# A change to a kernel

A Trainium2 kernel in raw Bass. Each change is traced through the code before it is run; then its result is given, and at the end why.

## The inputs

From the reference program:

~~~python
kernel_name = 'mk_xattn_ffn_d1_seqx_r8_4426e5'
~~~

The reference program's inputs, by name, type and shape:

~~~text
x: float32 [64, 128, 128]
ctx_1024: float32 [64, 120, 128]
mask_BxS2_bf0: bool [64, 120]
L0_xattn_Wq: float32 [128, 128]
L0_xattn_bq: float32 [128]
L0_xattn_Wk: float32 [128, 128]
L0_xattn_bk: float32 [128]
L0_xattn_Wv: float32 [128, 128]
L0_xattn_bv: float32 [128]
L0_xattn_Wo: float32 [128, 128]
L0_xattn_bo: float32 [128]
L0_ffn_Wr: float32 [8, 128]
L0_ffn_W1: float32 [8, 128, 512]
L0_ffn_b1: float32 [8, 512]
L0_ffn_W2: float32 [8, 512, 128]
L0_ffn_b2: float32 [8, 128]
~~~

## The kernel

This version passes the check below. Parts that the changes do not touch are left out, as marked.

~~~python
from contextlib import ExitStack
import concourse.bass as bass
from concourse import mybir
F32 = mybir.dt.float32
F32R = mybir.dt.float32r
U32 = mybir.dt.uint32
I32 = mybir.dt.int32
BF16 = mybir.dt.bfloat16
ALU = mybir.AluOpType
ACT = mybir.ActivationFunctionType
AX = mybir.AxisListType
P = 128
MASKED = -float(2**100)
EPS = 1e-5
class At:
    def __init__(self, quad, phase):
        self.quad, self.phase, self.parity = quad, phase, phase % 2
    def __add__(self, k):
        n = self.phase + k
        return At(self.quad + n // 4 if n // 4 else self.quad, n % 4)
    def count(self, each, more=0):
        return self.quad * (4 * each) + (self.phase * each + more)
    def uses(self, each, more=0):
        return self.quad * (2 * each) + (self.phase // 2 * each + each + more)
    def turns(self, each, more=0):
        return self.quad * each + (each + more)
def moe_attention(nc, x, ctx, mask, Wq, bq, Wk, bk, Wv, bv, Wo, bo, Wr, W1, b1, W2, b2, out):
    B, S, D = x.shape
    KL = ctx.shape[1]
    E, _, HID = W1.shape
    H, DH = 16, 8
    G, J = 4, 4
    R = 32
    HI2, MHI, MLO, MSK = 16, 24, 25, 26
    NCH = B // 2
    HC = HID // P
    TB = 512
    NTOK = B * S
    TN = TB // P
    NT = (2 * NTOK + E * (TB - 1)) // TB
    REGION = NTOK + TB
    SPARE = E * REGION
    ROW = D + 4
    NOWHERE = 1 << 20
# ... lines 45 to 49 left out
    with ExitStack() as st:
        sb = lambda name, shape, dt=F32: st.enter_context(nc.sbuf_tensor(name, shape, dt))
        sem = lambda name: st.enter_context(nc.semaphore(name))
        two = lambda name: [sem(f"{name}{k}") for k in range(2)]
        four = lambda name: [sem(f"{name}{k}") for k in range(4)]
        xres = sb("xres", [P, B, D])
        x2s = sb("x2s", [P, N2])
        ctxin = [sb(f"ctxin{k}", [KL, 2, D]) for k in range(2)]
        xn = [sb(f"xn{k}", [P, 2, D]) for k in range(2)]
        rows = [sb(f"rows{k}", [P, 2, 2, ROW]) for k in range(4)]
# ... lines 60 to 62 left out
        part = [sb(f"part{k}", [P, 2 * N2], F32R) for k in range(2)]
        qs = [sb(f"qs{k}", [P, 2, G, S], F32R) for k in range(2)]
        ks = [sb(f"ks{k}", [P, G, K2], F32R) for k in range(2)]
        qb = [sb(f"qb{k}", [P, 2, G, J, S], F32R) for k in range(2)]
        kb = [sb(f"kb{k}", [P, G, J, K2], F32R) for k in range(2)]
        vs_all = [sb(f"vs{k}", [P, 2, H, R]) for k in range(2)]
        vs = [v[0:KL] for v in vs_all]
        NP = 4
        pt_all = [sb(f"pt{k}", [P, J, S]) for k in range(NP)]
        pt = [p[0:KL] for p in pt_all]
        mx = sb("mx", [P, 2, G, J])
        negm = [sb(f"negm{k}", [J * G * 2, 2, S], F32R) for k in range(2)]
        ots = [sb(f"ots{k}", [P, G, S]) for k in range(2)]
        rden = sb("rden", [P, G, J])
        on = sb("on", [P, H, DH])
        onT = sb("onT", [P, S])
        wq3 = [sb(f"wq{k}", [P, G, J, R], F32R) for k in ("hi", "lo")]
# ... lines 80 to 94 stand in the diff
        bob = sb("bob", [P, D])
        ident = sb("ident", [P, P])
        wrT = sb("wrT", [P, E])
        wrraw = sb("wrraw", [E, D])
        stats = sb("stats", [P, 4, 6])
        mv = sb("mv", [P, 4, 2])
        ve = sb("ve", [P, 4])
        nve = sb("nve", [P, 4])
        vbits = sb("vbits", [P, 4], I32)
# ... lines 104 to 116 left out
        before = sb("before", [P, E], BF16)
        tri = sb("tri", [P, P], BF16)
        trif = sb("trif", [P, P])
        ones = sb("ones", [P, P], BF16)
        eidx = sb("eidx", [P, E])
        region = sb("region", [P, E])
# ... lines 123 to 126 left out
        idf = sb("idf", [P, 4])
        zrows = sb("zrows", [P, TN, ROW])
        cnt = sb("cnt", [1, E])
        thr = sb("thr", [1, E, NTOK // TB])
        over = sb("over", [1, E, NTOK // TB])
        cum = [sb(f"cum{k}", [1, E]) for k in range(4)]
        tix = sb("tix", [1, NT, E])
# ... lines 134 to 142 left out
        bsb = sb("bsb", [P, E, HC + 1])
        wsp = sb("wsp", [P, 2, 2, HID], F32R)
        hid = sb("hid", [P, 2, HID])
        braw = hid[0:E * (HC + 1), 0, 0:P]
# ... lines 147 to 149 left out
        flat = lambda t, spec: t[:].rearrange(f"{spec} -> p ({spec[2:]})")
# ... lines 151 to 154 left out
        xTh, xTl = ([kflat[k][:, 4 * HID + i * TB:4 * HID + (i + 1) * TB] for k in range(2)] for i in range(2))
        hhl = flat(qb[0], "p b g j q").rearrange("p (k c t) -> p k c t", k=2, c=HC)
        xrow = [rows[k][:].rearrange("p a b w -> p (a b) w") for k in range(4)]
        yT = flat(ots[0], "p g q")
        yrow = [vs_all[0][:, k].rearrange("p h r -> p (h r)").rearrange("p (n d) -> p n d", n=TN) for k in range(2)]
        NY = 4
        wflat = flat(wsp, "p k w n").bitcast(F32).rearrange("p (k b d) -> p k b d", k=NY, b=TN)
        yin = [pt_all, [wflat[:, k] for k in range(NY)]]
        bank = [st.enter_context(nc.psum_tensor(f"bank{k}", [P, 512], F32)) for k in range(8)]
        wide = bank[0:3]
        scores = bank[3:5]
# ... lines 166 to 179 stand in the diff
        qblk, kblk, mrow = two("qblk"), two("kblk"), two("mrow")
        v_full, v_taken = sem("v_full"), sem("v_taken")
        mx_done, nm_full, nm_split = sem("mx_done"), sem("nm_full"), sem("nm_split")
        b_full, exp_done, pv_done = sem("b_full"), sem("exp_done"), sem("pv_done")
        ot_taken, ott_full, rc_done, on_done = sem("ot_taken"), sem("ott_full"), sem("rc_done"), sem("on_done")
        ont_full, ont_taken, wo_full, x1_done = sem("ont_full"), sem("ont_taken"), sem("wo_full"), sem("x1_done")
        x2t_full, x2t_taken, rl_full, rl_taken = sem("x2t_full"), sem("x2t_taken"), sem("rl_full"), sem("rl_taken")
        top_max, top_sub, top_exp, top_chain, routed = (sem(k) for k in ("top_max", "top_sub", "top_exp", "top_chain", "routed"))
        pos_full, pos_taken, pos_chain, pos_done, hot_done, kept = (
            sem(k) for k in ("pos_full", "pos_taken", "pos_chain", "pos_done", "hot_done", "kept"))
        scat, rows2, ids_done = four("scat"), sem("rows2"), sem("ids_done")
        zrow_done, spare_done, b_in = sem("zrow_done"), sem("spare_done"), sem("b_in")
        wraw_in, wsplit, wsave = sem("wraw_in"), sem("wsplit"), sem("wsave")
        cnt_full, tables, tail_done = sem("cnt_full"), sem("tables"), sem("tail_done")
        x_tile, w1_tile, w2_tile, b_tile, y_out = four("x_tile"), four("w1_tile"), four("w2_tile"), four("b_tile"), four("y_out")
        xt_full, xt_hi, xt_lo, id_done = (sem(k) for k in ("xt_full", "xt_hi", "xt_lo", "id_done"))
        h_full, h_hi, h_val, h_lo = sem("h_full"), sem("h_hi"), sem("h_val"), sem("h_lo")
        yt_full, yt_taken, yr_full, yr_taken = sem("yt_full"), sem("yt_taken"), sem("yr_full"), sem("yr_taken")
        y_in, fin_a, fin_b = [sem(f"y_in{k}") for k in range(4)], sem("fin_a"), sem("fin_b")
        xd = nc.dram_tensor("xd", (SPARE + TB, ROW), F32, kind="Internal").ap()
        yd = nc.dram_tensor("yd", (2 * NTOK, D), F32, kind="Internal").ap()
        wd = nc.dram_tensor("wd", (E, P, 4 * HID), F32R, kind="Internal").ap()
        maskd = nc.dram_tensor("maskd", (B, KL), F32R, kind="Internal").ap()
        out_done = sem("out_done")
# ... lines 204 to 220 left out
        def alone(eng, semaphore, value):
            if not isinstance(value, int):
                value = eng.to_reg(value)
                eng.wait_ge(ident_done, 2)
            eng.wait_ge(semaphore, value)
        def has(n, ahead):
            return n is None or 0 <= n + ahead < NT
        def after(n, ahead, k):
            return n is None or n + ahead >= k
        def exists(s, back):
            return s is None or 0 <= s + back < NCH
        block = st.enter_context(nc.Block())
        @block.sync
        def _(sp):
# ... lines 235 to 267 stand in the diff
                if exists(n, 2):
                    c = s + 2
# ... lines 270 to 276 stand in the diff
                    if exists(n, 2):
                        sp.wait_ge(lnx_done, s.count(1, 3))
                    load_x(s + 4)
                if exists(n, 3) and (n is None or n >= -1):
                    sp.wait_ge(tx_full, s.count(1, 2))
                    load_ctx(s + 3)
                if exists(n, 1):
                    c = s + 1
# ... lines 285 to 291 stand in the diff
                                src, dst = src.rearrange("p b g q -> p (b g) q"), dst.rearrange("p b g j q -> p (b g) j q")
                            sp.dma_start(dst[:, :, j, :].bitcast(F32), src.bitcast(F32)).then_inc(done[c.parity], 16)
                    alone(sp, nm_split, c.count(2, 2))
                    sp.wait_ge(qblk[c.parity], c.uses(64))
                    for half in range(2):
                        row = MHI + half
                        sp.dma_start(qb[c.parity][row:row + 1].rearrange("a b g j q -> a (b g j) q").bitcast(F32),
                                     negm[c.parity][:, half, :].bitcast(F32)).then_inc(mrow[c.parity], 16)
# ... lines 300 to 304 left out
            for e in range(E):
                row = sp.value_load(tab_t[0:1, e:e + 1], min_val=0, max_val=SPARE - TB)
                sp.dma_start(xd[bass.ds(row, TB), :].rearrange("(p n) w -> p n w", p=P), zrows[:, :, :]).then_inc(tail_done, 16)
# ... lines 308 to 311 left out
            sp.wait_ge(spare_done, 16)
            def expert(t):
                return sp.value_load(tab_e[0:1, bass.ds(t.count(1), 1)], min_val=0, max_val=E - 1)
            def step(t, n):
                ahead = range(0, 5) if n == -1 else (4,)
                for d in ahead:
                    if has(n, d):
# ... lines 319 to 324 left out
                        sp.dma_start(xrow[f.phase][:, :, :],
                                     xd[bass.ds(row, TB), :].rearrange("(p n) w -> p n w", p=P)).then_inc(x_tile[f.phase], 16)
                        if after(n, d, 4):
                            sp.wait_ge(h_full, f.count(HC, -3 * HC))
                        sp.dma_start(wtile[f.phase][:, :, 0, :].bitcast(F32),
                                     wd.bitcast(F32)[bass.ds(e, 1)].rearrange("a p (k w n) -> (a p) k w n", k=2, w=2)[:, :, 0, :]).then_inc(w1_tile[f.phase], 16)
                    if has(n, d - 1):
# ... lines 332 to 335 left out
                        sp.dma_start(wtile[m.phase][:, :, 1, :].bitcast(F32),
                                     wd.bitcast(F32)[bass.ds(em, 1)].rearrange("a p (k w n) -> (a p) k w n", k=2, w=2)[:, :, 1, :]).then_inc(w2_tile[m.phase], 16)
                        if after(n, d - 1, 4):
                            sp.wait_ge(yt_taken, m.count(1, -3))
                        sp.dma_start(btile[m.phase][:, :], bsb[:, bass.ds(em, 1), :].rearrange("p a c -> p (a c)")).then_inc(b_tile[m.phase], 16)
# ... lines 341 to 344 left out
            def load_y(k, q):
                for i in range(2):
                    sp.dma_start(yin[i][k][:, :, :],
                                 yd[bass.ds(q * TB + i * NTOK, TB), :].rearrange("(b t) d -> t b d", t=P)).then_inc(y_in[k], 16)
# ... lines 349 to 352 left out
                    sp.wait_ge(fin_b, it * NY + (k + 1))
                    load_y(k, it * NY + (k + NY))
        @block.gpsimd
        def _(pool):
            g = nc.gpsimd
            g.memset(ident[:, :], 0.0).then_inc(ident_done, 1)
# ... lines 359 to 387 stand in the diff
                    g.indirect_dma_start(xd, bass.IndirectOffsetOnAxis(ap=posi[r.phase][:, bk:bk + 1], axis=0),
# ... lines 389 to 404 stand in the diff
                        alone(pool, w_full, s.count(12, 4))
                    g.tensor_scalar(xcTh[k][:, :], xcT[k][:, :], 1.0, 0.0, ALU.mult, ALU.add).then_inc(hi_done, 1)
                    alone(pool, hi_done, c.count(1, 1))
                    g.tensor_tensor(xcTl[k][:, :], xcT[k][:, :], xcTh[k][:, :], ALU.subtract).then_inc(hl_done, 1)
                if n in WSLOTS:
                    e = WSLOTS[n]
# ... lines 411 to 413 left out
                    g.tensor_scalar(wsp[:, 0], hid[:], 1.0, 0.0, ALU.mult, ALU.add).then_inc(wsplit, 1)
                    pool.wait_ge(wsplit, 2 * e + 1)
                    g.tensor_tensor(wsp[:, 1], hid[:], wsp[:, 0], ALU.subtract).then_inc(wsplit, 1)
                if exists(n, -1):
# ... lines 418 to 420 left out
                    g.tensor_scalar(rw[:, :, 1, 0:D], rw[:, :, 0, 0:D], 1.0, 0.0, ALU.mult, ALU.add).then_inc(rows2, 1)
                    g.tensor_scalar(rw[:, :, :, D:D + 1].bitcast(I32).rearrange("p b k a -> p (b k a)"), idf[:, :], 1.0, 0.0, ALU.mult, ALU.add).then_inc(rows2, 1)
                    alone(pool, rows2, r.count(3, 2))
                    g.tensor_scalar(idf[:, :], idf[:, :], 1.0, float(N2), ALU.mult, ALU.add).then_inc(rows2, 1)
# ... lines 425 to 428 left out
            def keep_places(t, n, d):
# ... lines 430 to 434 left out
                g.tensor_copy(idt[f.phase][:, :], xrow[f.phase][:, :, D:D + 1].bitcast(I32).rearrange("p n a -> p (n a)")).then_inc(id_done, 1)
# ... lines 436 to 450 left out
        def _(dve):
            v = nc.vector
            chain = [0]
            def link(ins):
                chain[0] += 1
                ins.then_inc(dve_chain, 1)
                dve.wait_ge(dve_chain, chain[0])
            def put(ins):
                chain[0] += 1
                ins.then_inc(dve_chain, 1)
            def settle():
                dve.wait_ge(dve_chain, chain[0])
            def normalise(m, first):
                s, k = m
                src = small[0][:, :].rearrange("p (h r) -> p h r", h=H)
# ... lines 466 to 475 left out
            def residual(m):
# ... lines 477 to 479 left out
                xb = xres[:, bass.ds(s.count(2, k), 1), :].rearrange("p a d -> p (a d)")
                v.tensor_tensor(xb, small[1][:, 0:D], xb, ALU.add).then_inc(x1_done, 1)
            def slot(s, n):
# ... lines 483 to 551 left out
                def position(k):
                    if not exists(n, -2):
                        return
                    if k == 0:
                        dve.wait_ge(pos_full, r.count(1, 1))
                        v.tensor_tensor(place[:], small[1][:, 16:16 + 2 * E].rearrange("p (b e) -> p b e", b=2),
                                        region[:].rearrange("p (a e) -> p a e", a=1).to_broadcast([P, 2, E]), ALU.add).then_inc(pos_taken, 1)
                        v.tensor_tensor(before[:, :], before[:, :], taken2[:, :], ALU.add).then_inc(pos_chain, 1)
# ... lines 560 to 565 left out
                    elif k == 2:
                        dve.wait_ge(pos_chain, r.count(3, 2))
                        v.tensor_reduce(posf[:, :], placed[:], op=ALU.add, axis=AX.X).then_inc(pos_chain, 1)
# ... lines 569 to 573 left out
                def norm_x():
                    if exists(n, 3):
# ... lines 576 to 579 left out
                        for b in range(2):
                            last = v.tensor_scalar(xn[f.parity][:, b:b + 1, :], xres[:, bass.ds(f.count(2, b), 1), :],
                                                   mv[:, b, 0:1], ys[1][:, b:b + 1], ALU.subtract, ALU.mult)
                        last.then_inc(lnx_done, 1)
                def norm_x1():
                    if exists(n, -1):
                        m = s + -1
                        dve.wait_ge(ln_chain, (s + 3).count(LN, 14))
                        if exists(n, -2):
                            dve.wait_ge(x2t_full, s.count(1, -1))
                        if exists(n, -5):
                            dve.wait_ge(scat[m.phase], m.turns(64, -64))
                        for b in range(2):
# ... lines 593 to 598 stand in the diff
                if exists(n, 1):
# ... lines 600 to 605 stand in the diff
                route(3)
                if exists(n, -1):
                    residual((s, -1))
                route(4)
                todo = []
                if exists(n, 3):
                    f = s + 3
                    dve.wait_ge(x_in[f.parity], f.uses(16))
                    todo += [(b, xres[:, bass.ds(f.count(2, b), 1), :]) for b in range(2)]
# ... lines 615 to 617 left out
                if todo:
                    if exists(n, 2):
                        dve.wait_ge(lnx_done, (s + 3).count(1))
# ... lines 621 to 633 left out
                if todo:
                    dve.wait_ge(ln_chain, (s + 3).count(LN, 2))
                    v.tensor_scalar(ve[:, :], mv[:, :, 1], EPS, None, ALU.add).then_inc(ln_chain, 1)
# ... lines 637 to 658 left out
                if exists(n, 1):
                    dve.wait_ge(nm_full, c.count(1, 1))
                    nsrc = small[0][0:J * G * 2, 0:S]
                    v.tensor_scalar(negm[k][:, 0, :], nsrc, -1.0, None, ALU.mult).then_inc(nm_split, 1)
                    dve.wait_ge(nm_split, c.count(2, 1))
                    v.scalar_tensor_tensor(negm[k][:, 1, :], nsrc, -1.0, negm[k][:, 0, :], ALU.mult, ALU.subtract).then_inc(nm_split, 1)
                if exists(n, -1):
                    alone(dve, rl_full, s.count(1))
                    lg = small[1][:, 0:2 * E].rearrange("p (b e) -> p b e", b=2)
                    if n != 1:
                        alone(dve, routed, s.count(1, -1))
                    for b in range(2):
                        last = v.max(top[:, b, :], lg[:, b, :])
                    last.then_inc(top_max, 1)
                    alone(dve, top_max, s.count(1))
                    for b in range(2):
                        last = v.max_index(tidx[:, b, :], top[:, b, :], lg[:, b, :])
                    last.then_inc(rl_taken, 1)
                    v.tensor_tensor(topd[:], top[:], top[:, :, 0:1].to_broadcast([P, 2, E]), ALU.subtract).then_inc(top_sub, 1)
# ... lines 678 to 685 stand in the diff
            link(v.memset(stats[:], 1.0))
            dve.wait_ge(ident_done, 2)
# ... lines 688 to 740 stand in the diff
            link(v.tensor_tensor(over[:], cnt[:].rearrange("a (e j) -> a e j", j=1).to_broadcast([1, E, NTOK // TB]), thr[:], ALU.is_gt))
            link(v.tensor_reduce(cum[0][:, :], over[:], op=ALU.add, axis=AX.X))
            for k, step in enumerate((1, 2, 4)):
                old, new = cum[k], cum[k + 1]
                link(v.tensor_copy(new[:, 0:step], old[:, 0:step]))
                link(v.tensor_tensor(new[:, step:E], old[:, step:E], old[:, 0:E - step], ALU.add))
            link(v.tensor_tensor(past[:], tix[:], cum[3][:].rearrange("a (j e) -> a j e", j=1).to_broadcast([1, NT, E]), ALU.is_ge))
            link(v.tensor_reduce(tile_e[:, :], past[:], op=ALU.add, axis=AX.X))
            link(v.tensor_tensor(pastn[:], past[:], cum[0][:].rearrange("a (j e) -> a j e", j=1).to_broadcast([1, NT, E]), ALU.mult))
            link(v.tensor_reduce(tile_s[:, :], pastn[:], op=ALU.add, axis=AX.X))
# ... lines 751 to 755 left out
            v.tensor_tensor(tab_t[:, :], cnt[:, :], region[0:1, :], ALU.add).then_inc(tables, 1)
            def lower(t, c):
                dve.wait_ge(h_val, t.count(HC, c + 1))
                v.tensor_tensor(hhl[:, 1, c, :], hid[:, c % 2, :], hhl[:, 0, c, :], ALU.subtract).then_inc(h_lo, 1)
            def lower_x(t):
                dve.wait_ge(xt_hi, t.count(1, 1))
                v.tensor_tensor(xTl[t.parity], bank[4][:, :], xTh[t.parity], ALU.subtract).then_inc(xt_lo, 1)
            def step(t, n):
                if n == -1:
                    lower_x(t + 1)
                for c in range(HC):
# ... lines 767 to 770 left out
                    if c == 2 and has(n, -1):
# ... lines 772 to 776 left out
                        v.tensor_tensor(yrow[p.parity][:], bank[6][:, :].rearrange("p (n d) -> p n d", n=TN),
                                        sht[p.phase][:].rearrange("p (n a) -> p n a", a=1).to_broadcast([P, TN, D]), ALU.mult).then_inc(yr_taken, 1)
                if has(n, 0):
# ... lines 780 to 783 left out
                    v.tensor_scalar(yT[:, :], ysum[t.parity][:, :], btile[t.phase][:, HC:HC + 1], None, ALU.add).then_inc(yt_taken, 1)
            tiles(dve, step)
            def combine(k, it):
                q = it * NY + k
                dve.wait_ge(y_in[k], it * 32 + 32)
                for i, done in enumerate((fin_a, fin_b)):
                    if i:
                        dve.wait_ge(fin_a, q + 1)
                    xb = xres[:, bass.ds(q * TN, TN), :]
                    v.tensor_tensor(xb, yin[i][k][:, :, :], xb, ALU.add).then_inc(done, 1)
            with dve.Fori(0, NQ // NY) as it:
                for k in range(NY):
                    combine(k, it)
# ... lines 797 to 813 stand in the diff
                width, used = ((KW, K2), (N2, N2))[u // 2]
                dst, src = (w[:, 0:2 * width].rearrange("p (g n) -> p g n", g=2)[:, :, 0:used] for w in (part[u % 2], wide[u % 3]))
                a.activation(dst, src, ACT.Identity, scale=rowsel[1 - u // 2][:, 0:1]).then_inc(w_part, 1)
            def exponentials(s, t, n):
                if exists(n, 0):
                    act.wait_ge(b_full, s.count(8, t + 1))
# ... lines 820 to 823 left out
            def slot(s, n):
# ... lines 825 to 830 left out
                for t in range(8):
# ... lines 832 to 839 left out
                    if t == 2 and exists(n, 1):
                        if n == -1:
                            act.wait_ge(vs_zero, 4)
# ... lines 843 to 845 left out
                        a.activation(vs[c.parity][:, :, :, 0:DH].rearrange("p b h d -> p (b h) d"),
                                     small[0][0:KL, 0:2 * D].rearrange("p (b h d) -> p (b h) d", b=2, h=H), ACT.Copy).then_inc(v_taken, 1)
# ... lines 848 to 871 left out
            def take_on(s, k):
# ... lines 873 to 877 left out
                a.activation(onT[:, :], small[1][:, 0:S], ACT.Copy).then_inc(ont_taken, 1)
            slots(act, slot)
            def upper_x(t, n, d):
                f = t + d
                act.wait_ge(xt_full, f.count(1, 1))
                if after(n, d, 2):
                    act.wait_ge(h_full, f.count(HC, -HC))
                a.activation(xTh[f.parity], bank[4][:, :], ACT.Copy).then_inc(xt_hi, 1)
            def step(t, n):
# ... lines 887 to 889 left out
                for c in range(HC):
                    if has(n, 1):
# ... lines 892 to 894 left out
                        act.wait_ge(h_full, f.count(HC, c + 1))
                        a.activation(hhl[:, 0, c, :], bank[c][:, :], ACT.Gelu, bias=bias).then_inc(h_hi, 1)
                        if c >= 2 or n != -1:
                            act.wait_ge(h_lo, f.count(HC, c - 1))
                        a.activation(hid[:, c % 2, :], bank[c][:, :], ACT.Gelu, bias=bias).then_inc(h_val, 1)
# ... lines 900 to 902 left out
            with act.Fori(0, NQ) as q:
                act.wait_ge(fin_b, q + 1)
                act.dma_start(out[bass.ds(q * TN, TN), :, :].rearrange("b s d -> s b d"),
                              xres[:, bass.ds(q * TN, TN), :]).then_inc(out_done, 16)
            act.wait_ge(out_done, 16 * NQ)
        @block.tensor
# ... lines 909 to 929 stand in the diff
                    pe.wait_ge(w_free, 1)
                if u == 0:
                    pe.wait_ge(hl_done, c.count(1, 1))
                    pe.wait_ge(mask_row[k], c.uses(16))
                for gg in range(2):
                    g = 2 * (u % 2) + gg
                    dst = wide[u % 3][:, gg * width:(gg + 1) * width]
                    hi, lo = (w[:, g].rearrange("p j r -> p (j r)") for w in halves)
                    t_.matmul(dst, hi, xcTh[k][:, cols], start=True, stop=False)
                    t_.matmul(dst, hi, xcTl[k][:, cols], start=False, stop=False)
                    t_.matmul(dst, lo, xcTh[k][:, cols], start=False, stop=False)
                    if u < 2:
                        last = t_.matmul(dst, am[:, g].rearrange("p j r -> p (j r)"), augx[k][:, :], start=False, stop=True)
                    else:
                        last = t_.matmul(dst, am[:, g].rearrange("p j r -> p (j r)"), ones2[:, :], start=False, stop=True)
                last.then_inc(w_full, 1)
            def values(c, n):
                if n == 0:
# ... lines 948 to 953 stand in the diff
                last.then_inc(v_full, 1)
            def turn_heads(s, k):
                pe.wait_ge(ot_taken, s.count(2, k + 1))
                for g in range(G):
                    last = t_.transpose(small[0][:, g * P:(g + 1) * P], ots[k % 2][:, g, :], ident[:, :])
                last.then_inc(ott_full, 1)
            def turn_on(s, k):
                pe.wait_ge(on_done, s.count(2, k + 1))
                t_.transpose(small[1][:, 0:S], on[:].rearrange("p h d -> p (h d)"), ident[:, :]).then_inc(ont_full, 1)
            def project_out(s, k):
                pe.wait_ge(ont_taken, s.count(2, k + 1))
                t_.matmul(small[1][:, 0:D], onT[:, :], wraw[:, 3, :], start=True, stop=True).then_inc(wo_full, 1)
            def by_query(c, u, n):
                b, g = divmod(u, G)
                if u == 0:
                    pe.wait_ge(kblk[c.parity], c.uses(64))
                pe.wait_ge(w_free, c.count(12, 4 + max(u - 2, 0)))
                t_.matmul(wide[(4 + u) % 3][:, 0:J * KL].rearrange("p (j k) -> p j k", j=J), qs[c.parity][:, b, g, :],
                          kb[c.parity][:, g, :, b * KL:(b + 1) * KL], start=True, stop=True).then_inc(w_full, 1)
            def by_key(s, t, n):
                b, g = divmod(t, G)
                if t == 0:
                    pe.wait_ge(mrow[s.parity], s.uses(32))
                if n != 0 or t >= 2:
                    pe.wait_ge(exp_done, s.count(8, t - 1))
                t_.matmul(scores[t % 2][0:KL, :].rearrange("p (j q) -> p j q", j=J), ks[s.parity][:, g, b * KL:(b + 1) * KL],
                          qb[s.parity][:, b, g, :, :], start=True, stop=True).then_inc(b_full, 1)
            def weigh(s, t, n):
                b, g = divmod(t, G)
# ... lines 983 to 996 stand in the diff
                    else:
                        pe.wait_ge(nm_split, s.count(2, 2))
                    turn_heads(s, -1)
                if exists(n, 1):
                    project(c, 1, n)
# ... lines 1002 to 1010 left out
                for t in range(8):
# ... lines 1012 to 1019 left out
                    if exists(n, 2) and t == 1:
                        f = s + 2
                        pe.wait_ge(lnx_done, f.count(1, 1))
                        pe.wait_ge(ctx_in[f.parity], f.uses(16))
# ... lines 1024 to 1035 left out
                    if exists(n, -2) and t == 2:
# ... lines 1037 to 1043 left out
                        for b in range(2):
                            dst = small[1][:, 16 + b * E:16 + (b + 1) * E]
# ... lines 1046 to 1161 left out
~~~

## The check

Each version is built for the chip and then run in the instruction-level simulator with its race detector on. The run must end, and the outputs must be finite and agree with the reference within bounds. A version can fail by a data race, a semaphore race, a deadlock, NaN or inf, wrong values, a read of memory that it has not written, or a refusal by the build. The simulator fills memory that was never written with NaN and refuses most reads of bytes that still belong to an earlier tile. The race detector takes semaphore waits and drains, with what follows from them, as order. Queue order serves between TensorE's matmuls and transposes, except in the row-tile case below; on another engine it does not order a compute instruction's write after an earlier compute instruction's read, whatever the distance. It also counts as data races, when nothing orders them, two engines on one PSUM bank and 32-partition quadrant, reads included; two matmuls from different row tiles of one tiling mode into one bank and quadrant; and two Pool instructions in which different Q7 cores both read or both write the same 16 partitions, the cores being counted from each operand's start partition. A wait on an engine's compute instruction covers its earlier compute instructions. Most reads of SBUF or PSUM bytes last written under another tensor's name are refused, padding included.

## Change 1, to the kernel above

~~~diff
--- before.py
+++ after.py
@@ -80,15 +80,14 @@
         wk3 = [sb(f"wk{k}", [P, G, J, R], F32R) for k in ("hi", "lo")]
         wst = [o[:].rearrange("p g (j r) -> p g j r", j=J) for o in ots]
         wraw = sb("wraw", [P, 4, D])
-        brow = sb("brow", [3, 2, D])
-        bst = [p[0:3].rearrange("p g (j r) -> p g j r", j=J) for p in pt_all]
-        augw = part[0][0:3, :].rearrange("p (g j r) -> p g j r", g=G, j=J)
+        brow = sb("brow", [2, 2, D])
+        bst = [p[0:3].rearrange("p g (j r) -> p g j r", j=J) for p in pt_all[0:2]]
+        augw = [p[0:3, :].rearrange("p (g j r) -> p g j r", g=G, j=J) for p in part[::-1]]
         aug = [sb(f"aug{k}", [P, G, J, R], F32R) for k in "qk"]
         augx = [sb(f"augx{k}", [P, KW], F32R) for k in range(2)]
         ones2 = sb("ones2", [P, N2], F32R)
         masku = sb("masku", [B, KL], mask.dtype)
         maskf = sb("maskf", [B, KL], F32R)
-        keep = sb("keep", [3, 1])
         rowsel = [sb(f"rowsel{k}", [P, 1]) for k in "qk"]
         bvb = sb("bvb", [P, D])
         bvT = sb("bvT", [P, P])
@@ -166,14 +165,15 @@
         heads = bank[5]
         small = bank[6:8]
         ysum = (bank[5], bank[7])
-        w_in, w_in2 = sem("w_in"), sem("w_in2")
+        w_in, w_in2, wqk_in, bias_in = (sem(k) for k in ("w_in", "w_in2", "wqk_in", "bias_in"))
+        blk_zero, zero_src, aug_zero, prep2 = two("blk_zero"), sem("zero_src"), sem("aug_zero"), sem("prep2")
         x_in, ctx_in = two("x_in"), two("ctx_in")
         mask_in, mask_f, mask_dram = sem("mask_in"), sem("mask_f"), sem("mask_dram")
         mask_row = two("mask_row")
-        ident_done, pool_done, bo_done = sem("ident_done"), sem("pool_done"), sem("bo_done")
+        ident_done, bo_done = sem("ident_done"), sem("bo_done")
         wst_zero, wst_done, wst_hi, vs_zero = sem("wst_zero"), sem("wst_done"), sem("wst_hi"), sem("vs_zero")
         prep = sem("prep")
-        wr_T, prep2 = sem("wr_T"), sem("prep2")
+        wr_T = sem("wr_T")
         lnx_done, ln2_done, ln_chain, dve_chain = sem("lnx_done"), sem("ln2_done"), sem("ln_chain"), sem("dve_chain")
         tx_full, tx_taken, hi_done, hl_done, xbo_done = (sem(k) for k in ("tx_full", "tx_taken", "hi_done", "hl_done", "xbo_done"))
         w_full, w_part, w_free = sem("w_full"), sem("w_part"), sem("w_free")
@@ -235,33 +235,38 @@
             def load_x(c):
                 sp.dma_start(xres[:, bass.ds(c.count(2), 2), :],
                              x[bass.ds(c.count(2), 2), :, :].rearrange("b s d -> s b d")).then_inc(x_in[c.parity], 16)
+            def load_ctx(c):
+                sp.dma_start(ctxin[c.parity][:, :, :],
+                             ctx[bass.ds(c.count(2), 2), :, :].rearrange("b s d -> s b d")).then_inc(ctx_in[c.parity], 16)
             load_x(At(0, 0))
-            for k, w in enumerate((Wq, Wk, Wv, Wo)):
+            sp.dma_start(masku[:, :], mask).then_inc(mask_in, 16)
+            for k, b in enumerate((bq, bk)):
+                sp.dma_start(brow[:, k, :], b.rearrange("(a n) -> a n", a=1).to_broadcast([2, D])).then_inc(bias_in, 16)
+            load_ctx(At(0, 0))
+            load_x(At(0, 1))
+            for k, w in ((2, Wv), (3, Wo)):
                 sp.dma_start(wraw[:, k, :], w).then_inc(w_in, 16)
-            for k, b in enumerate((bq, bk)):
-                sp.dma_start(brow[:, k, :], b.rearrange("(a n) -> a n", a=1).to_broadcast([3, D])).then_inc(w_in, 16)
+            sp.wait_ge(mask_f, 1)
+            sp.dma_start(maskd.bitcast(F32), maskf[:, :].bitcast(F32)).then_inc(mask_dram, 16)
+            load_ctx(At(0, 1))
             sp.dma_start(wrraw[:, :], Wr).then_inc(w_in, 16)
-            sp.dma_start(masku[:, :], mask).then_inc(mask_in, 16)
             sp.dma_start(braw[0:E * HC, :], b1.rearrange("e (c p) -> (e c) p", p=P)).then_inc(b_in, 16)
             sp.dma_start(braw[E * HC:E * HC + E, :], b2).then_inc(b_in, 16)
             sp.dma_start(bvb[:, :], bv.rearrange("(a n) -> a n", a=1).to_broadcast([P, D])).then_inc(w_in2, 16)
             sp.dma_start(bob[:, :], bo.rearrange("(a n) -> a n", a=1).to_broadcast([P, D])).then_inc(w_in2, 16)
-            def load_ctx(c):
-                sp.dma_start(ctxin[c.parity][:, :, :],
-                             ctx[bass.ds(c.count(2), 2), :, :].rearrange("b s d -> s b d")).then_inc(ctx_in[c.parity], 16)
-            load_ctx(At(0, 0))
-            load_x(At(0, 1))
-            load_ctx(At(0, 1))
-            sp.wait_ge(mask_f, 1)
-            sp.dma_start(maskd.bitcast(F32), maskf[:, :].bitcast(F32)).then_inc(mask_dram, 16)
             sp.wait_ge(mask_dram, 16)
-            sp.wait_ge(zrow_done, 2)
-            sp.dma_start(xd[SPARE:SPARE + TB, :].rearrange("(p n) w -> p n w", p=P), zrows[:, :, :]).then_inc(spare_done, 16)
             def slot(s, n):
+                if n == 0:
+                    sp.wait_ge(zrow_done, 2)
+                    sp.dma_start(xd[SPARE:SPARE + TB, :].rearrange("(p n) w -> p n w", p=P), zrows[:, :, :]).then_inc(spare_done, 16)
                 if n in WSLOTS:
                     e = WSLOTS[n]
                     if e >= 1:
                         sp.wait_ge(wsplit, 2 * e)
+                    else:
+                        sp.wait_ge(wr_T, 2)
+                        for k in range(2):
+                            sp.wait_ge(blk_zero[k], 32)
                     sp.dma_start(hid[:, 0, :], W1[e]).then_inc(wraw_in, 16)
                     sp.dma_start(hid[:, 1, :].rearrange("p (c n) -> p c n", c=HC),
                                  W2[e].rearrange("(c p) n -> p c n", p=P)).then_inc(wraw_in, 16)
@@ -270,7 +275,7 @@
                     if n is None or n >= 0:
                         sp.wait_ge(w_full, s.count(12, 4))
                     if n is not None and n < 0:
-                        sp.wait_ge(prep, 1)
+                        sp.wait_ge(aug_zero, 8)
                     sp.dma_start(augx[c.parity][2:3, 0:K2].bitcast(F32).rearrange("a (b k) -> a b k", b=2),
                                  maskd.bitcast(F32)[bass.ds(c.count(2), 2), :].rearrange("(a b) k -> a b k", a=1)).then_inc(mask_row[c.parity], 16)
                 if exists(n, 4):
@@ -285,7 +290,7 @@
                     for ready, dense, blocks, done in ((2, ks, kb, kblk), (4, qs, qb, qblk)):
                         sp.wait_ge(w_free, c.count(12, ready))
                         if n is not None and n < 1:
-                            sp.wait_ge(pool_done, 4)
+                            sp.wait_ge(blk_zero[c.parity], 32)
                         for j in range(J):
                             src, dst = (x[c.parity][R * j:R * j + R] for x in (dense, blocks))
                             if blocks is qb:
@@ -359,29 +364,43 @@
             pool.wait_ge(ident_done, 1)
             g.affine_select(out=ident[:, :], in_=ident[:, :], compare_op=ALU.not_equal, fill=1.0, base=0,
                             pattern=[[-1, P]], channel_multiplier=1).then_inc(ident_done, 1)
+            g.memset(hid[:, 1, :], 0.0).then_inc(zero_src, 1)
             for k in range(2):
-                g.memset(kb[k][:, :, :, :].bitcast(F32), 0.0).then_inc(pool_done, 1)
-                g.memset(qb[k][:].bitcast(F32), 0.0).then_inc(pool_done, 1)
+                g.memset(augx[k][:].bitcast(F32), 0.0).then_inc(aug_zero, 1)
+            g.memset(ones2[:].bitcast(F32), 0.0).then_inc(aug_zero, 1)
             for k in range(2):
-                g.memset(vs[k][:], 0.0).then_inc(vs_zero, 1)
-            pool.wait_ge(vs_zero, 2)
+                g.memset(aug[k][:].bitcast(F32), 0.0).then_inc(aug_zero, 1)
+            pool.wait_ge(aug_zero, 5)
+            g.memset(ones2[0:2, :].bitcast(F32), 1.0).then_inc(aug_zero, 1)
             for k in range(2):
-                g.memset(vs[k][:, :, :, DH:DH + 1], 1.0).then_inc(vs_zero, 1)
-            g.memset(trif[:, :], 1.0).then_inc(kept, 1)
-            pool.wait_ge(kept, 1)
-            g.affine_select(out=trif[:, :], in_=trif[:, :], compare_op=ALU.is_gt, fill=0.0, base=0,
-                            pattern=[[1, P]], channel_multiplier=-1).then_inc(kept, 1)
-            g.memset(zrows[:, :, :], 0.0).then_inc(zrow_done, 1)
-            pool.wait_ge(zrow_done, 1)
-            g.memset(zrows[:, :, D:D + 1].bitcast(I32), NOWHERE).then_inc(zrow_done, 1)
-            for k in range(4):
-                g.memset(rows[k][:, :, :, D:ROW], 0.0).then_inc(kept, 1)
-            g.iota(eidx[:, :], [[1, E]], base=0, channel_multiplier=0, allow_small_or_imprecise_dtypes=True).then_inc(kept, 1)
-            g.iota(region[:, :], [[REGION, E]], base=0, channel_multiplier=0, allow_small_or_imprecise_dtypes=True).then_inc(kept, 1)
-            g.iota(idf[:, :], [[S, 2], [NTOK, 2]], base=0, channel_multiplier=1, allow_small_or_imprecise_dtypes=True).then_inc(kept, 1)
-            g.iota(thr[:], [[0, E], [TB, NTOK // TB]], base=0, channel_multiplier=0, allow_small_or_imprecise_dtypes=True).then_inc(kept, 1)
-            g.iota(tix[:], [[1, NT], [0, E]], base=0, channel_multiplier=0, allow_small_or_imprecise_dtypes=True).then_inc(kept, 1)
-            pool.wait_ge(kept, 11)
+                g.memset(augx[k][0:3, :].bitcast(F32), 1.0).then_inc(aug_zero, 1)
+            def fill():
+                for k in range(2):
+                    g.memset(vs[k][:], 0.0).then_inc(vs_zero, 1)
+                pool.wait_ge(vs_zero, 2)
+                for k in range(2):
+                    g.memset(vs[k][:, :, :, DH:DH + 1], 1.0).then_inc(vs_zero, 1)
+                g.memset(trif[:, :], 1.0).then_inc(kept, 1)
+                pool.wait_ge(kept, 1)
+                g.affine_select(out=trif[:, :], in_=trif[:, :], compare_op=ALU.is_gt, fill=0.0, base=0,
+                                pattern=[[1, P]], channel_multiplier=-1).then_inc(kept, 1)
+                g.memset(zrows[:, :, :], 0.0).then_inc(zrow_done, 1)
+                pool.wait_ge(zrow_done, 1)
+                g.memset(zrows[:, :, D:D + 1].bitcast(I32), NOWHERE).then_inc(zrow_done, 1)
+                for k in range(4):
+                    g.memset(rows[k][:, :, :, D:ROW], 0.0).then_inc(kept, 1)
+                g.iota(eidx[:, :], [[1, E]], base=0, channel_multiplier=0, allow_small_or_imprecise_dtypes=True).then_inc(kept, 1)
+                g.iota(region[:, :], [[REGION, E]], base=0, channel_multiplier=0, allow_small_or_imprecise_dtypes=True).then_inc(kept, 1)
+                g.iota(idf[:, :], [[S, 2], [NTOK, 2]], base=0, channel_multiplier=1, allow_small_or_imprecise_dtypes=True).then_inc(kept, 1)
+                g.iota(thr[:], [[0, E], [TB, NTOK // TB]], base=0, channel_multiplier=0, allow_small_or_imprecise_dtypes=True).then_inc(kept, 1)
+                g.iota(tix[:], [[1, NT], [0, E]], base=0, channel_multiplier=0, allow_small_or_imprecise_dtypes=True).then_inc(kept, 1)
+                pool.wait_ge(kept, 11)
+            def add_bias(c):
+                alone(pool, lnx_done, c.count(1, 1))
+                for b in range(2):
+                    xb = xres[:, bass.ds(c.count(2, b), 1), :]
+                    last = g.tensor_tensor(xb, xb, bob[:, :].rearrange("p (a d) -> p a d", a=1), ALU.add)
+                last.then_inc(xbo_done, 1)
             def scatter(r):
                 alone(pool, pos_done, r.count(1, 1))
                 for bk in range(4):
@@ -389,16 +408,16 @@
                                          rows[r.phase][:, bk // 2, bk % 2, :], None,
                                          bounds_check=SPARE - 1, oob_is_err=False).then_inc(scat[r.phase], 16)
             def slot(s, n):
+                if n == -1:
+                    fill()
+                if n == 0:
+                    pool.wait_ge(bo_done, 4)
+                    add_bias(At(0, 0))
+                    add_bias(At(0, 1))
                 if exists(n, 2):
                     c = s + 2
-                    if n == -2:
-                        pool.wait_ge(bo_done, 4)
-                    alone(pool, lnx_done, c.count(1, 1))
-                    for b in range(2):
-                        xb = xres[:, bass.ds(c.count(2, b), 1), :]
-                        last = g.tensor_tensor(xb, xb, bob[:, :].rearrange("p (a d) -> p a d", a=1), ALU.add)
-                    last.then_inc(xbo_done, 1)
-                if exists(n, 2):
+                    if n is None or n >= 0:
+                        add_bias(c)
                     k = c.parity
                     pool.wait_ge(tx_taken, c.count(1, 1))
                     if n is None or n >= 0:
@@ -593,6 +612,8 @@
                             last = v.tensor_scalar(rows[m.phase][:, b:b + 1, 0, 0:D], xres[:, bass.ds(m.count(2, b), 1), :],
                                                    mv[:, 2 + b, 0:1], ys[1][:, 2 + b:3 + b], ALU.subtract, ALU.mult)
                         last.then_inc(ln2_done, 1)
+                if n == 0:
+                    second_weights()
                 if exists(n, -1):
                     normalise((s, -1), False)
                 route(0)
@@ -600,6 +621,8 @@
                     unsplit(0)
                     route(1)
                     unsplit(1)
+                    if n == 0:
+                        output_bias()
                 else:
                     route(1)
                 route(2)
@@ -678,8 +701,10 @@
                 position(2)
                 norm_x()
                 position(3)
-            v.memset(wst[0][:], 0.0)
+            v.memset(wst[0][:], 0.0).then_inc(wst_zero, 1)
             v.memset(wst[1][:], 0.0).then_inc(wst_zero, 1)
+            for k in range(2):
+                put(v.memset(bst[k][:], 0.0))
             put(v.memset(mv[:], 1.0))
             for k in range(2):
                 put(v.memset(xcT[k][:, N2 + K2:N2 + KW], 0.0))
@@ -688,53 +713,46 @@
             slot(At(-1, 1), -3)
             dve.wait_ge(mask_in, 16)
             v.tensor_copy(maskf[:, :], masku[:, :]).then_inc(mask_f, 1)
-            for k in range(4):
-                put(v.memset(bst[k][:], 0.0))
-            put(v.memset(ones2[:].bitcast(F32), 0.0))
-            for k in range(2):
-                put(v.memset(augx[k][:].bitcast(F32), 0.0))
-                put(v.memset(aug[k][:].bitcast(F32), 0.0))
-            settle()
-            put(v.memset(ones2[0:2, :].bitcast(F32), 1.0))
-            for k in range(2):
-                put(v.memset(augx[k][0:3, :].bitcast(F32), 1.0))
-            put(v.memset(bst[2][:, :, :, MSK:MSK + 1], MASKED))
-            put(v.memset(bst[0][:, :, :, MSK:MSK + 1], 1.0))
-            put(v.memset(bst[1][:, :, :, MHI:MLO + 1], 1.0))
-            dve.wait_ge(ident_done, 2)
+            put(v.memset(bst[1][:, :, :, MSK:MSK + 1], MASKED))
             idv = ident[:, :].rearrange("p (j r) -> p j r", j=J)
             for k, r0 in ((0, 16), (1, 8)):
                 put(v.tensor_reduce(rowsel[k][:, :], idv[:, :, r0:r0 + 8], op=ALU.add, axis=AX.XY))
-            dve.wait_ge(w_in, 7 * 16)
-            link(v.tensor_scalar(keep[:, :], ident[0:3, 2:3], -1.0, 1.0, ALU.mult, ALU.add))
-            for k in range(2):
+            dve.wait_ge(bias_in, 32)
+            settle()
+            put(v.memset(bst[1][0:2, :, :, MSK:MSK + 1], 0.0))
+            put(v.memset(bst[1][0:2, :, :, MHI:MLO + 1], 1.0))
+            put(v.memset(bst[0][0:2, :, :, MSK:MSK + 1], 1.0))
+            for k in (1, 0):
                 bsrc = brow[:, k, :].rearrange("a (g j d) -> a (g j) d", g=G, j=J)
                 for c in range(3):
-                    put(v.tensor_copy(bst[k][:].rearrange("a g j r -> a (g j) r")[:, :, 8 * c:8 * c + 8], bsrc))
-            dve.wait_ge(bo_done, 1)
-            v.tensor_copy(bvT[:, :], bank[3][:, 0:P]).then_inc(bo_done, 1)
-            dve.wait_ge(w_in2, 32)
-            dve.wait_ge(bo_done, 3)
-            v.tensor_tensor(bob[:, :], bank[4][:, 0:D], bob[:, :], ALU.add).then_inc(bo_done, 1)
+                    put(v.tensor_copy(bst[k][0:2].rearrange("a g j r -> a (g j) r")[:, :, 8 * c:8 * c + 8], bsrc))
             settle()
-            for k in range(2):
-                link(v.tensor_scalar(bst[k][:], bst[k][:], keep[:, 0:1], None, ALU.mult))
+            for k in (1, 0):
+                put(v.tensor_scalar(augw[k], bst[k][:], ident[0:3, 1:2], None, ALU.mult))
+            dve.wait_ge(aug_zero, 8)
+            for k, halves in ((1, wk3), (0, wq3)):
+                dve.wait_ge(wst_hi, 2 - k)
+                put(v.tensor_tensor(halves[1][:], wst[1 - k][:], halves[0][:], ALU.subtract))
                 if k == 1:
-                    link(v.scalar_tensor_tensor(bst[3][:], bst[2][:], ident[0:3, 2:3], bst[1][:], ALU.mult, ALU.add))
-                src = bst[3] if k == 1 else bst[0]
-                link(v.tensor_scalar(augw[:], src[:], ident[0:3, 1:2], None, ALU.mult))
-                link(v.tensor_tensor(aug[k][0:3], src[:], augw[:], ALU.subtract))
-            for k, halves in enumerate((wk3, wq3)):
-                dve.wait_ge(wst_hi, k + 1)
-                put(v.tensor_tensor(halves[1][:], wst[k][:], halves[0][:], ALU.subtract))
-            dve.wait_ge(wr_T, 2)
-            put(v.tensor_copy(bsb[:, :, 0:HC], small[0][:, E:E + E * HC].rearrange("p (e c) -> p e c", e=E)))
-            put(v.tensor_copy(bsb[:, :, HC:HC + 1], small[0][:, E + E * HC:2 * E + E * HC].rearrange("p (e a) -> p e a", a=1)))
-            v.tensor_copy(wrT[:, :], small[0][:, 0:E]).then_inc(prep, 1)
-            dve.wait_ge(kept, 11)
-            put(v.tensor_copy(tri[:, :], trif[:, :]))
-            put(v.memset(ones[:, :], 1.0))
-            link(v.memset(before[:, :], 0.0))
+                    settle()
+                v.tensor_tensor(aug[k][0:3], bst[k][:], augw[k], ALU.subtract).then_inc(prep, 1)
+            settle()
+            def second_weights():
+                dve.wait_ge(bo_done, 1)
+                dve.wait_ge(wr_T, 2)
+                v.tensor_copy(bvT[:, :], heads[:, 192:320]).then_inc(bo_done, 1)
+                put(v.tensor_copy(bsb[:, :, 0:HC], heads[:, E:E + E * HC].rearrange("p (e c) -> p e c", e=E)))
+                put(v.tensor_copy(bsb[:, :, HC:HC + 1], heads[:, E + E * HC:2 * E + E * HC].rearrange("p (e a) -> p e a", a=1)))
+                v.tensor_copy(wrT[:, :], heads[:, 0:E]).then_inc(prep2, 1)
+                dve.wait_ge(kept, 11)
+                put(v.tensor_copy(tri[:, :], trif[:, :]))
+                put(v.memset(ones[:, :], 1.0))
+                put(v.memset(before[:, :], 0.0))
+            def output_bias():
+                dve.wait_ge(w_in2, 32)
+                dve.wait_ge(bo_done, 3)
+                v.tensor_tensor(bob[:, :], heads[:, 64:192], bob[:, :], ALU.add).then_inc(bo_done, 1)
+                settle()
             slots(dve, slot)
             dve.wait_ge(cnt_full, 1)
             link(v.tensor_copy(cnt[:, :], small[0][0:1, 0:E]))
@@ -797,17 +815,27 @@
         @block.scalar
         def _(act):
             a = nc.scalar
-            act.wait_ge(wst_zero, 1)
-            act.wait_ge(w_in, 7 * 16)
+            def clear(k):
+                for blocks, spec in ((kb[k], "p g j n"), (qb[k], "p b g j q")):
+                    dst = flat(blocks, spec).bitcast(F32).rearrange("p (a n) -> p a n", a=8)
+                    src = hid[:, 1:2, 0:dst.shape[2]].to_broadcast(list(dst.shape))
+                    act.dma_start(dst, src).then_inc(blk_zero[k], 16)
+            for k, w in ((1, Wk), (0, Wq)):
+                act.dma_start(wraw[:, k, :], w).then_inc(wqk_in, 16)
+            act.wait_ge(zero_src, 1)
+            clear(0)
+            act.wait_ge(wst_zero, 2)
+            act.wait_ge(wqk_in, 32)
             for k, (raw, halves) in enumerate(((1, wk3), (0, wq3))):
                 wsrc = wraw[:, raw, :].rearrange("p (h d) -> p h d", h=H)
                 for c in range(3):
                     a.activation(wst[k][:].rearrange("p g j r -> p (g j) r")[:, :, 8 * c:8 * c + 8], wsrc, ACT.Copy).then_inc(wst_done, 1)
                 act.wait_ge(wst_done, 3 * k + 3)
                 a.activation(halves[0][:], wst[k][:], ACT.Copy).then_inc(wst_hi, 1)
+            clear(1)
             def halve(c, u, n):
-                if n == -1 and u == 0:
-                    act.wait_ge(prep, 1)
+                if n == -1 and u < 2:
+                    act.wait_ge(prep, 1 + u)
                 act.wait_ge(w_full, c.count(12, u + 1))
                 if u >= 2:
                     act.wait_ge(w_free, c.count(12, u - 1))
@@ -909,21 +937,24 @@
         def _(pe):
             t_ = nc.tensor
             pe.wait_ge(ident_done, 2)
-            pe.wait_ge(w_in, 7 * 16)
-            pe.wait_ge(b_in, 32)
-            t_.transpose(small[0][:, 0:E], wrraw[:, :], ident[0:E, 0:E]).then_inc(wr_T, 1)
-            nb = E * (HC + 1)
-            t_.transpose(small[0][:, E:E + nb], braw[:, :], ident[0:nb, 0:nb]).then_inc(wr_T, 1)
-            pe.wait_ge(w_in2, 32)
-            t_.transpose(bank[3][:, 0:P], bvb[:, :], ident[:, :]).then_inc(bo_done, 1)
-            pe.wait_ge(bo_done, 2)
-            t_.matmul(bank[4][:, 0:D], bvT[:, :], wraw[:, 3, :], start=True, stop=True).then_inc(bo_done, 1)
+            def second_weights():
+                pe.wait_ge(w_in, 3 * 16)
+                pe.wait_ge(b_in, 32)
+                pe.wait_ge(w_in2, 32)
+                t_.transpose(heads[:, 192:320], bvb[:, :], ident[:, :]).then_inc(bo_done, 1)
+                t_.transpose(heads[:, 0:E], wrraw[:, :], ident[0:E, 0:E]).then_inc(wr_T, 1)
+                nb = E * (HC + 1)
+                t_.transpose(heads[:, E:E + nb], braw[:, :], ident[0:nb, 0:nb]).then_inc(wr_T, 1)
+            def output_bias():
+                pe.wait_ge(bo_done, 2)
+                pe.wait_ge(prep2, 1)
+                t_.matmul(heads[:, 64:192], bvT[:, :], wraw[:, 3, :], start=True, stop=True).then_inc(bo_done, 1)
             def project(c, u, n):
                 k = c.parity
                 halves, cols, am = (((wk3, slice(N2, N2 + KW), aug[1]), (wq3, slice(0, N2), aug[0]))[u // 2])
                 width = (KW, N2)[u // 2]
-                if n == -1 and u == 0:
-                    pe.wait_ge(prep, 1)
+                if n == -1 and u in (0, 2):
+                    pe.wait_ge(prep, 1 + u // 2)
                 if n != -1:
                     pe.wait_ge(w_free, c.count(12, u - 2))
                 elif u == 3:
@@ -948,6 +979,8 @@
                     pe.wait_ge(nm_split, 2)
                 elif n != -1:
                     pe.wait_ge(on_done, (c + -1).count(2))
+                else:
+                    pe.wait_ge(w_in, 3 * 16)
                 for b in range(2):
                     last = t_.matmul(small[0][0:KL, b * D:(b + 1) * D],
                                      xcT[c.parity][:, N2 + b * KL:N2 + (b + 1) * KL], wraw[:, 2, :], start=True, stop=True)
@@ -983,14 +1016,20 @@
                 pe.wait_ge(exp_done, s.count(8, t + 1))
                 if g == 0 and not (n == 0 and b == 0):
                     pe.wait_ge(ot_taken, s.count(2, b))
+                elif g == 0:
+                    pe.wait_ge(bo_done, 4)
                 for j in range(J):
                     last = t_.matmul(heads[R * j:R * j + R, g * S:(g + 1) * S], vs[s.parity][:, b, G * g + j, :],
                                      pt[t % NP][:, j, :], start=True, stop=True, tile_position=(0, R * j))
                 last.then_inc(pv_done, 1)
             def slot(s, n):
                 c = s + 1
+                if n == 0:
+                    second_weights()
                 if exists(n, 1):
                     project(c, 0, n)
+                if n == 0:
+                    output_bias()
                 if exists(n, -1):
                     if n == NCH:
                         pe.wait_ge(x2t_taken, NCH - 1)
~~~

### Trace

1. Inventory, in the diff's order.
 - `brow` shrinks to 2 partitions. `bst` lies over `pt0`, `pt1`. `augw` becomes `part1`, `part0` for k = 0, 1. `keep` goes.
 - Semaphores `wqk_in`, `bias_in`, `blk_zero`, `zero_src`, `aug_zero` are new; `pool_done` goes.
 - SP: loads reordered, the spare store moved to slot 0, new waits before `W1[0]`, and `aug_zero`/`blk_zero` waits.
 - Pool: zeroes `hid[:,1,:]`, `augx`, `ones2`, `aug`; `fill()` moves to slot -1; the bias adds for chunks 0 and 1 move to slot 0.
 - DVE: new bias construction; `second_weights` and `output_bias` move into slot 0, on `heads` (bank 5).
 - ACT: loads Wk/Wq, clears `kb`/`qb` by DMA, `halve` waits on `prep`.
 - PE: the weight transposes move to slot 0, with new waits in `project`, `values`, `weigh`.

2. Does `aug_zero` reach 8, and in a safe order? `augx` gives 2, `ones2` 1, `aug` 2, which makes 5. Pool waits for 5, then `ones2[0:2]` and two `augx[k][0:3]` bring it to 8. SP waits for 8 before the mask row overwrites partition 2. DVE waits for 8 before `aug[k][0:3]`. PE's `prep` wait inherits this. Nothing overlaps unordered.

3. Are the bias rows still right? `bst[1]` is zeroed by `put`, and `link(v.memset(stats...))` waits for the whole chain before `bst[1][..., MSK:MSK+1] = MASKED`. After `settle()`, rows 0 and 1 get MSK = 0 and columns 24, 25 = 1, and the copies fill columns 0 to 23. Row 2 holds only MASKED. `bst[0]` has MSK = 1 on rows 0 and 1, and row 2 is zero. Formerly `keep` zeroed row 2 and `ident[...,2:3]` selected MASKED, so the contents match. Multiplying by `ident[0:3,1:2]` keeps row 1 only. The subtraction leaves the rounded value in row 0, the remainder in row 1 and MASKED in row 2. Correct values.

4. Is DVE's own read-after-write covered? The Trainium skill's VectorE page says that its DRAIN does not make this safe without a semaphore. A `settle()` precedes `augw`. The k = 1 pass, which runs first, settles again after both `augw` writes, so the k = 0 pass reads `augw[0]` safely as well.

5. Order k = (1, 0) against ACT: `wst_hi` 1 belongs to `wk3`/`wst[0]`, and DVE k = 1 waits `2 - k = 1` and uses `wst[1-k] = wst[0]`. For k = 0 it is 2 and `wst[1]`. `prep` 1 means wk3 low and `aug[1]` ready; 2 means wq3 low and `aug[0]` ready. PE waits `1 + u // 2` at u = 0 and 2, which matches.

6. Can `halve` overwrite `augw` too early? u = 0 writes `part[0]` = `augw[1]` after `prep` 1, whose instruction is its last reader. u = 1 writes `part[1]` = `augw[0]` after `prep` 2. Both are ordered; `pt` and `ots` writes by ACT come after `prep` 2 also. `rowsel` is older than `prep` 1.

7. The zero DMAs. The source `hid[:, 1:2, 0:n]` is broadcast 8 times; a source may repeat, by the DMA page. `qb` has 2·4·4·128 = 4096 floats per partition, so n = 512, within HID, which is 512. ACT waits `zero_src` 1. Each `blk_zero[k]` receives 2·16 = 32, the full total of both transfers. SP waits for 32 at c.parity for n = -1 (parity 0) and n = 0 (parity 1) before writing the diagonal blocks. `braw` uses `hid[..., 0, ...]`, disjoint from half 1.

8. Reuse of `hid` by `W1[0]`: SP waits `wr_T` 2 and both `blk_zero` at 32, covering the bias transpose and the zero reads. Does it deadlock? `wr_T` now comes from PE slot 0, so a WSLOTS entry at n = -1 could block SP ahead of the block DMAs. WSLOTS is left out; with first key 0 or later, PE gets there without that SP slot's later work. This stays unseen.

9. Loads: `w_in` counts Wv, Wo, Wr = 48, and PE waits for the full 48 in `values` at n = -1 and in `second_weights`. `bias_in` is 32 and `wqk_in` 32. The full totals avoid the partial-count trap of shared semaphores. SP stops at `mask_f`, which DVE gives after slot -3 from `x_in` and `mask_in`, both issued earlier.

10. Bank 5 in slot 0. PE writes columns 192:320, 0:E and E:E+nb. DVE waits `bo_done` 1 and `wr_T` 2 before any read, so no write runs beside it. PE's `output_bias` waits `bo_done` 2 and `prep2` 1; `prep2` follows all four reads. It writes 64:192, `bo_done` 3; DVE reads and gives 4; `weigh` at t = 0 waits for 4. If E = 8 and HC = 4, the transposes end at column 48. No PSUM collision, and the `start=True` clears hit no open group.

11. Does slot 0 close a cycle? PE: second weights, `project(c,0)`, `output_bias`, then `project(c,1)`. DVE: `second_weights`, `unsplit(0)`, `unsplit(1)`, then `output_bias`. The PE half needs only DVE's `second_weights`, which needs PE's first transposes and `kept` 11 from Pool slot -1. `unsplit(1)` needs `project(c,1)`, issued before the t loop. ACT's placement of `halve` is partly left out, but `weigh` is the only PE instruction newly waiting for 4.

12. Pool slot 0 waits for `bo_done` 4, then adds chunks 0, 1 and 2. Slots -2 and -1 skip adding, so each chunk is added once and in order. `residual` first runs at n = 0, after `output_bias`. The chunk's `lnx_done` wait keeps the adds after normalisation. Nothing DVE does before `output_bias` visibly needs Pool slot 0.

13. `fill()` precedes Pool's slot -1 work and waits only on itself. ACT's `vs_zero` 4 wait, SP's `zrow_done` 2 at slot 0 and DVE's `kept` 11 are all met. `tri`, `ones`, `before`, `bsb` and `wrT` are written before `bo_done` 4, which PE meets before their use.

14. Weighing: no fault closes. The riskiest new access is the sharing of bank 5 between weight preparation and `heads`, closed by `pe.wait_ge(bo_done, 4)` in `weigh`. What remains is the unseen WSLOTS and the ACT slot order, either of which could only give a deadlock. The forecast is a pass.

Verdict before the run: it passes the check (chance of passing: 80 in 100).

### Result

The version passed the check. It also gave the right result on a Trainium2 chip.

## Why change 1 passed

A near version failed with a data race:

~~~text
PsumBankConflict: PSUM bank conflict (core 0): DVE READ(bank5) and the earlier PE WRITE(bank5) both use PSUM bank 5, partitions 0-31, and nothing orders them: the earlier instruction is PE instruction #53 and engine DVE is only synchronized with PE instructions through #52.
Prior Instruction I-6879 :  PE Matmult out=[dt.float32@bank5_set:[[512, 128], [1, 8]]] in=[dt.float32@ident_set:[[128, 8], [1, 8]], dt.float32@wrraw_set:[[128, 8], [1, 128]]] start_tensor_calc=True stop_tensor_calc=True is_transpose=True tile_size=(32, 128) tile_position=(0, 0)  update:S[wr_T]++1
[cut]
~~~

From that version to this one:

~~~diff
--- before.py
+++ after.py
@@ -740,6 +740,6 @@
             def second_weights():
                 dve.wait_ge(bo_done, 1)
+                dve.wait_ge(wr_T, 2)
                 v.tensor_copy(bvT[:, :], heads[:, 192:320]).then_inc(bo_done, 1)
-                dve.wait_ge(wr_T, 2)
                 put(v.tensor_copy(bsb[:, :, 0:HC], heads[:, E:E + E * HC].rearrange("p (e c) -> p e c", e=E)))
                 put(v.tensor_copy(bsb[:, :, HC:HC + 1], heads[:, E + E * HC:2 * E + E * HC].rearrange("p (e a) -> p e a", a=1)))
@@ -948,4 +948,5 @@
             def output_bias():
                 pe.wait_ge(bo_done, 2)
+                pe.wait_ge(prep2, 1)
                 t_.matmul(heads[:, 64:192], bvT[:, :], wraw[:, 3, :], start=True, stop=True).then_inc(bo_done, 1)
             def project(c, u, n):
@@ -1018,5 +1019,4 @@
                 elif g == 0:
                     pe.wait_ge(bo_done, 4)
-                    pe.wait_ge(prep2, 1)
                 for j in range(J):
                     last = t_.matmul(heads[R * j:R * j + R, g * S:(g + 1) * S], vs[s.parity][:, b, G * g + j, :],
~~~

The change is most exposed in bank 5. `second_weights` and `output_bias` now put weight preparation into `heads`, with PE writing columns 192:320, then 0:8 and 8:48, then 64:192, while DVE reads the same bank.

The deciding rule is stated by the check and by the Trainium skill's PSUM page: two engines must not be on one bank and 32-partition quadrant at once, even in disjoint columns. Column separation therefore protects nothing.

In this version DVE takes `dve.wait_ge(bo_done, 1)` and `dve.wait_ge(wr_T, 2)` before its first read, so all three transposes are finished. PE then takes `pe.wait_ge(prep2, 1)` before the 64:192 matmul. `prep2` is raised by the last of DVE's four reads. After that `bo_done` 3 orders DVE's bias read, and 4 orders the first `weigh`.

The near version had the `wr_T` wait after the `bvT` copy. Its message names PE #53, the `wrraw` transpose that raises `wr_T`, with DVE synchronized only through #52, likely the `bvb` transpose behind `bo_done` 1. The DVE read is likely the `bvT` copy. The near version also took `prep2` only in `weigh`, leaving the bias matmul unordered against the `bsb` and `wrT` reads. That second pair is not named by the message and was not run on its own.

The trace in hindsight. Step 10 decided it: it orders all transposes before the first DVE read, and the bias matmul after the fourth. Step 14 is incomplete where it says the bank 5 sharing is "closed by `pe.wait_ge(bo_done, 4)` in `weigh`": that wait orders the first `weigh` after the preparation, but the near version had it too and still failed inside the preparation. The lines it leaves out are the `wr_T` wait ahead of the `bvT` copy and the `prep2` wait in `output_bias`, both waits named in step 10. The recounts hold: `aug_zero` 8, `blk_zero` 32, `w_in` 48, last transpose column 48. Step 8 rested on the left-out WSLOTS and step 11 partly on left-out ACT lines; the pass settles both doubts, as no deadlock arose.

To carry over. When preparation work is moved into a PSUM bank shared by several small results, check that every PE write to that bank and quadrant is waited for before the first read by another engine, and every such read before the next PE write, whatever the columns.
